# Encoder chain: four attentions, Fourier mixing, local attention, mixture of experts

A Trainium2 kernel in raw Bass, and a series of changes to it. Each change is traced through the code, then its result is given.

The kernel keeps activations as 128 features by 2048 tokens in SBUF and runs normalisations, Fourier mixing, several attention variants, feed-forward and mixture-of-experts layers over four chunks of 512 tokens. For each of the attentions `AW`, `AG`, `AL` and `AR`, queries and keys are split into three bf16 parts, stored to DRAM scratch by SP, and loaded back per head group and batch as stacked rows `qst` and `kst`, which lie in the large buffer `stf`. TensorE makes scores and products in PSUM, ScalarE computes exponentials and normalisation factors, VectorE does projections' elementwise work, ReLU scores and residuals, and Pool does the third parts, value copies and memsets. Each engine has its own instruction stream, and counted semaphores are the only order between them. At the start, VectorE zeroes `stf` and sets the epsilon columns, and SP copies a zero block of `stf` into the padding of the key scratch.

## The inputs

The reference program's inputs, by name, type and shape:

~~~text
L0_attn_a_x: float32 [2, 1024, 128]
L0_attn_a_w_in: float32 [384, 128]
L0_attn_a_w_out: float32 [128, 128]
L0_attn_b_norm1_w: float32 [128]
L0_attn_b_norm2_w: float32 [128]
L0_attn_b_g_wq: float32 [128, 128]
L0_attn_b_g_kv_down: float32 [128, 32]
L0_attn_b_g_k_up: float32 [32, 32]
L0_attn_b_g_v_up: float32 [32, 32]
L0_attn_b_g_wo: float32 [128, 128]
L0_attn_b_l_wq: float32 [128, 128]
L0_attn_b_l_wk: float32 [128, 32]
L0_attn_b_l_wv: float32 [128, 32]
L0_attn_b_l_wo: float32 [128, 128]
L0_ffn_w_freq_real: float32 [128, 128]
L0_ffn_w_freq_imag: float32 [128, 128]
L0_ffn_bias: float32 [128]
L1_attn_a_W: float32 [128, 128]
L1_attn_a_b: float32 [128]
L1_attn_b_sf_w: float32 [128, 128]
L1_attn_b_sf_b: float32 [128]
L1_attn_b_mask: float32 [128, 128]
L1_attn_b_wq: float32 [128, 128]
L1_attn_b_bq: float32 [128]
L1_attn_b_wk: float32 [128, 128]
L1_attn_b_bk: float32 [128]
L1_attn_b_wv: float32 [128, 128]
L1_attn_b_bv: float32 [128]
L1_attn_b_wo: float32 [128, 128]
L1_attn_b_bo: float32 [128]
L1_attn_b_ff1_w: float32 [512, 128]
L1_attn_b_ff1_b: float32 [512]
L1_attn_b_ff2_w: float32 [128, 512]
L1_attn_b_ff2_b: float32 [128]
L1_attn_b_g1: float32 [128]
L1_attn_b_b1: float32 [128]
L1_attn_b_g2: float32 [128]
L1_attn_b_b2: float32 [128]
L1_attn_b_g3: float32 [128]
L1_attn_b_b3: float32 [128]
L1_ffn_input_ids: int32 [2, 64]
L1_ffn_gate_w: float32 [16, 128]
L1_ffn_gate_b: float32 [16]
L1_ffn_w13: float32 [16, 128, 128]
L1_ffn_w2: float32 [16, 128, 64]
L1_ffn_w13_s: float32 [128, 128]
L1_ffn_w2_s: float32 [128, 64]
~~~

## The kernel

This version passes the check below. Parts that the changes do not touch are left out, as marked.

~~~python
from contextlib import ExitStack
import numpy as np
import concourse.bass as bass
from concourse import mybir
F32 = mybir.dt.float32
BF16 = mybir.dt.bfloat16
BF16_NP = mybir.dt.np(BF16)
ALU = mybir.AluOpType
ACT = mybir.ActivationFunctionType
AX = mybir.AxisListType
B, S, E = 2, 1024, 128
T = B * S
CH = 512
NC = T // CH
CB = S // CH
P = 128
H, D = 16, E // 16
KVH = 4
G = 4
NG = H // G
KT = S // P
VW = 2 * D
ROWS = 9 * D
PAD = 64
SL = S + PAD
XROWS = 16
WIN_A, WIN_L = 64, 32
W_A, W_L = P + WIN_A, P + WIN_L
NEG = -1e30
SCALE = float(1.0 / np.sqrt(np.float32(D)))
NE, INTER, TOPK = 16, 64, 4
ROUTE = 2.5
NPAIR = NE // 2
FF = 4 * E
NORMS = 13
LANE = 20
AW, AG, AL, AR = 0, 1, 2, 3
GQA = (False, True, True, False)
ROPE = (False, True, True, False)
U_AW, U_F0, U_AG, U_AL, U_F1, U_LOC, U_M0, U_SF, U_AR, U_FF, U_M1 = range(11)
R_AW, R_AG, R_AL, R_LOC, R_AR = range(5)
RECIP_OF = {AW: R_AW, AG: R_AG, AL: R_AL, AR: R_AR}
WCOLS = [
    ("a_wq", 128), ("a_wk", 128), ("a_wv", 128), ("a_wo", 128),
    ("g_wq", 128), ("g_wqr", 128), ("g_wo", 128), ("g_kvd", 128), ("g_kup", 32), ("g_kupr", 32), ("g_vup", 32),
    ("l_wq", 128), ("l_wqr", 128), ("l_wk", 32), ("l_wkr", 32), ("l_wv", 32), ("l_wo", 128),
    ("f_re", 128), ("f_im", 128), ("loc_w", 128),
    ("sf_w", 128), ("sf_m", 128), ("r_wq", 128), ("r_wk", 128), ("r_wv", 128), ("r_wo", 128), ("r_bv", 128),
    ("ff1", FF), ("ff2", FF), ("gate_w", NE), ("gate_b", NE),
    ("w_gate", NPAIR * 128 + INTER), ("w_up", NPAIR * 128 + INTER), ("w_down", NPAIR * 128 + 128),
]
VCOLS = ["n1", "n2", "f_b", "loc_b", "sf_b", "r_bq", "r_bk", "r_bo", "ff1_b0", "ff1_b1", "ff1_b2", "ff1_b3",
         "ff2_b", "g1", "b1", "g2", "b2", "g3", "b3"]
CCOLS = [("dft_c", 128), ("dft_s", 128), ("dft_ns", 128), ("idft_c", 128), ("idft_ns", 128), ("ident", 128),
         ("center", 128), ("mean", 128), ("ones", 128), ("head_q", 128), ("head_k", 32), ("offdiag", 128),
         ("near", P * (2 * KT - 1))]
BCOLS = [("ident", 128), ("band_q", 2 * W_A), ("band_a", 2 * W_A), ("band_l", 2 * W_L), ("causal", 128),
# ... lines 58 to 64 left out
WAT, WN = columns(WCOLS)
CAT, CN = columns(CCOLS)
BAT, BN = columns(BCOLS)
VAT = {name: i for i, name in enumerate(VCOLS)}
def build(nc, xt, wp, vp, cp, bp, rope_q, rope_k, bias_q, bias_k, out):
    ctx = ExitStack()
    with ctx:
        def sb(name, shape, dt):
            return ctx.enter_context(nc.sbuf_tensor(name, shape, dt))
        def sem(name):
            return ctx.enter_context(nc.semaphore(name))
# ... lines 76 to 115 left out
        cparts = stf[:, 2 * T:2 * T + 768].bitcast(BF16).rearrange("p (t i e) -> p t i e", i=3, e=32)
        shared = work[:, 12 * CH:14 * CH].rearrange("p (m s) -> p m s", m=2)
        ffh = work[:, 0:8 * CH].rearrange("p (m k s) -> p m k s", m=2, k=4)
        ps = ctx.enter_context(nc.psum_tensor("ps", [P, 8, CH], F32))
        def bank(i):
            return ps[:, i, :]
        def two(i):
            return ps[:, i:i + 2, :].rearrange("p a s -> p (a s)")
        def w_(name, rows=P):
            a, b = WAT[name]
            return wsb[0:rows, a:b]
        def c_(name, rows=P):
            a, b = CAT[name]
            return csb[0:rows, a:b]
        def b_(name):
            a, b = BAT[name]
            return bsb[:, a:b]
        def v_(name, rows=P):
            return vsb[0:rows, VAT[name]:VAT[name] + 1]
        def ch(t, c):
            return t[:, c * CH:(c + 1) * CH]
        scr_q = nc.dram_tensor("scr_q", (B, NG, 3, D, G * S), BF16, kind="Internal").ap()
        scr_k = nc.dram_tensor("scr_k", (B, NG, 3, D, G * SL), BF16, kind="Internal").ap()
        scr_kg = nc.dram_tensor("scr_kg", (B, KVH, 3, D, SL), BF16, kind="Internal").ap()
        scr_o = nc.dram_tensor("scr_o", (NG, P, T), F32, kind="Internal").ap()
        s_x = sem("x_loaded")
        s_w = sem("weights_loaded")
        s_cst = sem("constants_loaded")
        s_rope = sem("rope_loaded")
        s_set = sem("memory_set")
        s_zero = sem("stack_rows_zeroed")
        s_fa = sem("fourier_a")
        s_fb = sem("fourier_b")
        n_cen = sem("norm_centered")
        n_sq = sem("norm_squared")
        n_var = sem("norm_variance")
        n_ln = sem("norm_log")
        n_r = sem("norm_factor")
        n_half = sem("norm_scaled")
        n_z = sem("norm_done")
        s_lin = sem("layer_out")
        s_res = sem("residual_done")
# ... lines 158 to 215 left out
        A = []
# ... lines 217 to 248 left out
        N_OF = {AW: 0, AG: 3, AL: 4, AR: 10}
# ... lines 250 to 252 left out
        def outputs(u, c):
            return 4 * (u - (u > U_LOC)) + c + 1
        def spread_bank(c, j):
            return 4 + (c + 1 + (c + j) % 2) % 4
        ROUTE_STEPS = 16
# ... lines 258 to 263 left out
        LAG = (1, 2, 2, 1)
        MAX_AFTER = (2, 2, 2, 2, 2, 2, 2, 2)
        STEPS = 6
        UNITS = 5 * G + 1
        @block.sync
        def _(sp):
            for c in range(NC):
                sp.dma_start(ch(x, c), xt[:, c * CH:(c + 1) * CH]).then_inc(s_x, 16)
            sp.dma_start(csb[:], cp).then_inc(s_cst, 16)
            sp.dma_start(bsb[:], bp).then_inc(s_cst, 16)
            sp.dma_start(vsb[:], vp).then_inc(s_cst, 16)
            half = WAT["g_wq"][0]
            sp.dma_start(wsb[:, 0:half], wp[:, 0:half]).then_inc(s_w, 16)
# ... lines 277 to 280 left out
            def store_parts(a, b):
                for i in range(3):
                    for t in range(2):
                        rows = KVH * D if t and GQA[a] else P
                        dst = scr_q if t == 0 else (scr_kg if GQA[a] else scr_k)
                        done = 8 * a + 2 * (CB * b + CB - 1) + t + 1
                        sp.wait_ge([p_1, p_2, p_3][i], done)
                        if dst is scr_kg:
                            to = dst[b, :, i].rearrange("g d s -> d g s")[:, :, PAD:SL]
                        else:
                            to = dst[b, :, i].rearrange("g d (h s) -> g (d h) s", h=G)
                            if t:
                                to = to[:, :, PAD:SL]
                        sp.dma_start(to, wbf[0:rows, t, b, i]).then_inc(s_scr[b], 16)
                sp.wait_ge(s_scr[b], 16 * 6 * (a + 1))
            def load_stacks(a, g, b):
                q = A[a]
                parts = scr_q[b, bass.ds(g, 1)].rearrange("g i d s -> (g i) d s")
                for i in range(3):
                    sp.dma_start(qst[3 * D * i:3 * D * (i + 1), b].rearrange("p h s -> p (h s)"),
                                 parts[i:i + 1].broadcast_to([3, D, G * S])).then_inc(q["stack"][b], 16)
                nh = 1 if GQA[a] else G
                parts = (scr_kg if GQA[a] else scr_k)[b, bass.ds(g, 1)].rearrange("g j d s -> g (j d) s")
                sp.dma_start(kst[0:ROWS, b, 0:nh, :].rearrange("p h s -> p (h s)"),
                             parts.broadcast_to([3, 3 * D, nh * SL])).then_inc(q["stack"][b], 16)
                if a == AW:
                    sp.dma_start(qst[ROWS:ROWS + XROWS, b], bias_q[:, bass.ds(G * g, G), :])\
                      .then_inc(q["stack"][b], 16)
                    sp.dma_start(kst[ROWS:ROWS + XROWS, b], bias_k[:, bass.ds(G * g, G), :])\
                      .then_inc(q["stack"][b], 16)
            def load_max(g, b):
                sp.wait_ge(w_n, 4 * (2 * g + b + 1))
                for i in range(3):
                    r = ROWS + XROWS - 3 + i
                    sp.dma_start(qst[r:r + 1, b].rearrange("p g s -> p (g s)"), mxp[:, b, i, :]).then_inc(w_l[b], 16)
            def store_out(a, g, b, last):
                q = A[a]
                sp.wait_ge(q["oev"][b], g + 2)
                if last:
                    for k, t in ((1, dt_), (0, ot)):
                        for g4 in range(G):
                            to = D * (G * g + g4)
                            sp.dma_start(t[to:to + D, b * S:(b + 1) * S],
                                         oev[32 * g4 + k * D:32 * g4 + (k + 1) * D, b, :])\
                              .then_inc((s_ol if k == 0 else s_dl)[b], 16)
                    return
                sp.dma_start(scr_o[bass.ds(g, 1), :, b * S:(b + 1) * S].rearrange("g p s -> (g p) s"),
                             oev[:, b, :]).then_inc(q["st"][b], 16)
            def attention(a):
                q = A[a]
                for b in range(B):
                    sp.sem_inc(q["st"][b], 16)
                if a != AW:
                    sp.wait_ge(s_zero, a)
                for b in range(B):
                    store_parts(a, b)
                    load_stacks(a, 0, b)
                if a == AW:
                    load_max(0, 0)
                def body(g, last):
                    for b in range(B):
                        if not last:
                            if a in (AW, AL):
                                sp.wait_ge(q["unit"][1], 8 * g + 4 * b + 4)
                            else:
                                sp.wait_ge(q["unit"][2], 14 * g + 7 * b + 7)
                            load_stacks(a, g + 1, b)
                        if a == AW and not (last and b == B - 1):
                            load_max(g + (b + 1) // B, (b + 1) % B)
                        store_out(a, g, b, last)
                with sp.Fori(0, NG - 1) as g:
                    body(g, False)
                for b in range(B):
                    sp.wait_ge(q["st"][b], 16 * NG)
                    for k, t in ((1, dt_), (0, ot)):
                        src = scr_o[0:NG - 1].rearrange("g (q r) s -> (g q) r s", q=G)
                        sp.dma_start(t[0:G * D * (NG - 1), b * S:(b + 1) * S],
                                     src[:, k * D:(k + 1) * D, b * S:(b + 1) * S])\
                          .then_inc((s_ol if k == 0 else s_dl)[b], 16)
                body(NG - 1, True)
            sp.wait_ge(s_set, 1)
            zeros = stf[0:B * NG * 3 * D // 2, 0:G * PAD].bitcast(BF16)
            sp.dma_start(scr_k.rearrange("b g i d (h s) -> (b g i d h) s", h=G)[:, 0:PAD], zeros).then_inc(s_pad, 16)
            sp.dma_start(scr_kg.rearrange("b g i d s -> (b g i d) s")[:, 0:PAD],
                         zeros[:, 0:2 * PAD]).then_inc(s_pad, 16)
# ... lines 366 to 378 left out
        def _(pool):
            def rest_of(a):
                def third(m):
                    k = 8 * a + m
                    c, t = m // 2, m % 2
                    r = KVH * D if t and GQA[a] else P
                    pool.wait_ge(p_2, k + 1)
                    part = wbf[0:r, t, c // CB, :, (c % CB) * CH:(c % CB + 1) * CH]
                    nc.gpsimd.tensor_tensor(part[:, 2], rem[0:r, t], part[:, 1], ALU.subtract).then_inc(p_3, 1)
                for m in range(2 * NC + LAG[a]):
                    if ROPE[a] and m < 2 * NC:
                        k, kr, t = 8 * a + m, 8 * a + m - 8, m % 2
                        r = KVH * D if t else P
                        pool.wait_ge(p_r, kr + 1)
                        if m >= 2:
                            pool.wait_ge(p_1, k - 1)
                            pool.wait_ge(p_r1, k - 1)
                        nc.gpsimd.tensor_tensor(qf[0:r, t], rope_t[0:r, t, 0], rope_t[0:r, t, 2], ALU.mult)\
                            .then_inc(p_fn, 1)
                    if m >= LAG[a]:
                        third(m - LAG[a])
            def group_values(a):
                q = A[a]
                pool.wait_ge(p_vf, 4 * (a + 1))
                pool.wait_ge(p_3, 8 * (a + 1))
                nvh, nh = (1, 1) if GQA[a] else (G, G)
                with pool.Fori(0, NG) as g:
                    for b in range(B):
                        pool.wait_ge(q["oev"][b], g + 1)
                        nc.gpsimd.tensor_copy(vg[:, b, :, 0:nh, :],
                                              vf[:, b * KT:(b + 1) * KT, bass.ds(nvh * g, nvh), :])\
                            .then_inc(q["vg"][b], 1)
            def reciprocal(i):
                for c in range(NC):
                    d = ch(dloc if i == R_LOC else dt_, c)
                    pool.wait_ge(d_0, 4 * i + c + 1)
                    nc.gpsimd.tensor_tensor(rcp[:, 1, c], d, rcp[:, 0, c], ALU.mult).then_inc(d_u, 1)
            def attention(a):
                if a != AW:
                    pool.wait_ge(s_res, 4 * {AG: U_AW, AL: U_AG, AR: U_M0}[a] + 4)
                    nc.gpsimd.memset(stf[64:P, :], 0.0).then_inc(s_zero, 1)
                    pool.wait_ge(s_zero, a)
                rest_of(a)
                group_values(a)
                reciprocal(RECIP_OF[a])
            def moe_layer(i):
                pool.wait_ge(s_res, 4 * (U_LOC, U_AR)[i] + 4)
                nc.gpsimd.memset(cparts, 0.0).then_inc(m_z, 1)
                pool.wait_ge(m_z, 2 * i + 1)
                nc.gpsimd.memset(comb[96:P, :], 0.0).then_inc(m_z, 1)
                pool.wait_ge(m_z, 2 * i + 2)
                for c in range(NC + 1):
                    k = NC * i + c
                    if c < NC:
                        pool.wait_ge(e_a, k + 1)
                        if c >= 2:
                            pool.wait_ge(e_y, k - 1)
                            pool.wait_ge(e_x, k - 1)
                        nc.gpsimd.tensor_tensor(moe[0:INTER, 5, c % 2], moe[0:INTER, 3, c % 2],
                                                moe[0:INTER, 4, c % 2], ALU.mult).then_inc(e_m, 1)
                    if c:
                        pool.wait_ge(e_m, min(k + 1, NC * i + NC))
                        pool.wait_ge(e_o, k)
                        nc.gpsimd.tensor_tensor(ch(x, c - 1), ch(x, c - 1), shared[:, (c - 1) % 2], ALU.add)\
                            .then_inc(e_x, 1)
            pool.wait_ge(s_cst, 48)
            attention(AW)
            attention(AG)
            attention(AL)
            for v in range(B * KT):
                t = v % KT
                blk = work[:, (4 + v % 2) * S + t * P:(4 + v % 2) * S + (t + 1) * P]
                pool.wait_ge(l_e, v + 1)
                nc.gpsimd.tensor_tensor(blk, blk, c_("offdiag"), ALU.mult).then_inc(l_p, 1)
            reciprocal(R_LOC)
            moe_layer(0)
            attention(AR)
            moe_layer(1)
        @block.scalar
        def _(act):
            def norm(n):
                src, _, kind, _, _, _ = nrm(n)
                for c in range(NC):
                    i = 4 * n + c
                    if kind == "ln":
                        act.wait_ge(n_cen, i + 1 - 4 * (n > 3) - 4 * (n > 4))
                        nc.scalar.activation(nsq[:, c], bank(c), ACT.Square).then_inc(n_sq, 1)
                    else:
                        wait_source(act, n, c)
                        nc.scalar.activation(nsq[:, c], ch(src, c), ACT.Square).then_inc(n_sq, 1)
                e = eps[:, 0:1] if kind == "ln" else eps[:, 1:2]
                for c in range(NC):
                    i = 4 * n + c
                    act.wait_ge(n_var, i + 1)
                    nc.scalar.activation(nrr[:, c], bank(4 + c), ACT.Ln, bias=e).then_inc(n_ln, 1)
                    act.wait_ge(n_ln, i + 1)
                    nc.scalar.activation(nrr[:, c], nrr[:, c], ACT.Exp, scale=-0.5).then_inc(n_r, 1)
# ... lines 476 to 519 left out
            def band_soft(a):
                q = A[a]
                w = W_A if a == AW else W_L
                parts_are_stored(a)
                for i in range(2):
                    act.sem_inc(q["soft"][i], 1)
                with act.Fori(0, NG) as g:
                    for b in range(B):
                        for st in range(2):
                            act.wait_ge(q["pv"][st], 2 * g + b + 1)
                            for g4 in range(G):
                                k = G * st + g4
                                act.wait_ge(q["unit"][k % 2], 8 * g + 4 * b + k // 2 + 1)
                                src = ps[:, 2 * (k % 2):2 * (k % 2) + 2, 0:2 * w]
                                dst = prob[:, st, g4].rearrange("p (a s) -> p a s", a=2)[:, :, 0:2 * w]
                                nc.scalar.activation(dst, src, ACT.Exp, scale=SCALE).then_inc(q["soft"][k % 2], 1)
# ... lines 536 to 571 left out
            def moe_layer(i):
                act.wait_ge(m_log, i + 1)
                nc.scalar.activation(rt[:, 0:16 * NE], bank(7)[:, 0:16 * NE], ACT.Exp, scale=-1.0)\
                    .then_inc(m_e, 1)
                for c in range(NC + 1):
                    k = NC * i + c
                    if c < NC:
                        act.wait_ge(e_gu, k + 1)
                        if c >= 2:
                            act.wait_ge(e_m, k - 1)
                        nc.scalar.activation(moe[0:INTER, 3, c % 2], ps[0:INTER, c % 2, :], ACT.Silu)
                        nc.scalar.activation(moe[0:INTER, 4, c % 2], ps[0:INTER, 2 + c % 2, :], ACT.Copy)\
                            .then_inc(e_a, 1)
                    if c:
                        act.wait_ge(e_y, k)
                        if c > 2:
                            act.wait_ge(e_x, k - 2)
                        nc.scalar.activation(shared[:, (c - 1) % 2], bank(4 + c - 1), ACT.Copy).then_inc(e_o, 1)
                for c in range(NC):
                    act.wait_ge(m_t, NC * i + c + 1)
                    nc.scalar.activation(comb[0:96, c * CH:(c + 1) * CH], bank(4 + c)[0:96], ACT.Copy)\
                        .then_inc(m_cs, 1)
                for c in range(NC):
                    for j in range(NPAIR):
                        k = (i * NC + c) * NPAIR + j
                        act.wait_ge(m_gu, k + 1)
                        if k >= 2:
                            act.wait_ge(m_su, k - 1)
                        nc.scalar.activation(moe[:, 0, k % 2], bank(k % 2), ACT.Silu).then_inc(m_sg, 1)
            LOG_EXP = "natural_log_exp_and_others"
            nc.scalar.preload_act_table_set(LOG_EXP)
            act.wait_ge(s_cst, 48)
            act.wait_ge(s_set, 3)
            norm(0)
            parts_of(AW)
            band_soft(AW)
            reciprocal(R_AW)
            norm(1)
            norm(2)
            norm(3)
            parts_of(AG)
            full_soft(AG)
            reciprocal(R_AG)
            norm(4)
            parts_of(AL)
            band_soft(AL)
            reciprocal(R_AL)
            norm(5)
            norm(6)
            for c in range(NC):
                act.wait_ge(l_xt, c + 1)
                nc.scalar.activation(ch(xtr, c), bank(c), ACT.Identity, bias=v_("loc_b")).then_inc(l_xc, 1)
            for v in range(B * KT):
                act.wait_ge(l_w, v + 1)
                nc.scalar.activation(work[:, (2 + v % 2) * S:(3 + v % 2) * S], work[:, (v % 2) * S:(v % 2 + 1) * S],
                                     ACT.Tanh).then_inc(l_th, 1)
                act.wait_ge(l_th, v + 1)
# ... lines 629 to 631 left out
                nc.scalar.activation(work[:, (4 + v % 2) * S:(5 + v % 2) * S],
                                     work[:, (2 + v % 2) * S:(3 + v % 2) * S], ACT.Exp).then_inc(l_e, 1)
            nc.scalar.preload_act_table_set(LOG_EXP)
            reciprocal(R_LOC)
# ... lines 636 to 642 left out
            full_soft(AR)
            reciprocal(R_AR)
            norm(11)
            for c in range(NC):
                for j in range(FF // P):
                    k = 4 * c + j
                    act.wait_ge(f_h, k + 1)
                    if c >= 2:
                        act.wait_ge(s_lin, outputs(U_FF, c - 2))
                    nc.scalar.activation(ffh[:, c % 2, j], bank(j), ACT.Relu,
                                         bias=v_(f"ff1_b{j}")).then_inc(f_r, 1)
            norm(12)
            moe_layer(1)
        @block.vector
        def _(dve):
            nc.vector.memzero(stf[:]).then_inc(s_set, 1)
            nc.vector.memset(eps[:, 0:1], 1e-5).then_inc(s_set, 1)
            nc.vector.memset(eps[:, 1:2], 1e-6).then_inc(s_set, 1)
            nc.vector.memset(vf[:, :, :, D:VW], 1.0).then_inc(s_set, 1)
            nc.vector.memzero(ps[:, 6:8, :]).then_inc(s_set, 1)
            def norm(n):
                src, dst, kind, g, b, _ = nrm(n)
                for c in range(NC):
                    i = 4 * n + c
                    dve.wait_ge(n_r, i + 1)
                    if kind == "rms":
                        nc.vector.scalar_tensor_tensor(out=ch(dst, c), in0=ch(src, c), scalar=v_(g), in1=nrr[:, c],
                                                       op0=ALU.mult, op1=ALU.mult).then_inc(n_z, 1)
                    elif g is None:
                        nc.vector.tensor_tensor(ch(dst, c), bank(c), nrr[:, c], ALU.mult).then_inc(n_z, 1)
                    else:
                        nc.vector.scalar_tensor_tensor(out=ch(dst, c), in0=bank(c), scalar=v_(g), in1=nrr[:, c],
                                                       op0=ALU.mult, op1=ALU.mult).then_inc(n_half, 1)
                        dve.wait_ge(n_half, 4 * (n - 9) + c + 1)
                        nc.vector.tensor_scalar(ch(dst, c), ch(dst, c), v_(b), None, ALU.add).then_inc(n_z, 1)
            def residual(u, dst, c, bias=None, src=None):
                dve.wait_ge(s_lin, outputs(u, c))
                last = u in (U_AL, U_FF)
                if bias is None:
                    ins = nc.vector.tensor_tensor(ch(dst, c), bank(4 + c), ch(dst, c), ALU.add)
                else:
                    ins = nc.vector.scalar_tensor_tensor(out=ch(dst, c), in0=bank(4 + c), scalar=v_(bias),
                                                         in1=ch(dst, c), op0=ALU.add, op1=ALU.add)
                if not last:
                    ins.then_inc(s_res, 1)
                    return
                ins.then_inc(s_mid, 1)
                dve.wait_ge(s_mid, (4 if u == U_FF else 0) + c + 1)
                nc.vector.tensor_tensor(ch(x, c), ch(x, c), ch(h, c), ALU.add).then_inc(s_res, 1)
            def project(a):
                nvh = KVH if GQA[a] else H
                def rotary(m):
                    k, kr, c, t = 8 * a + m, 8 * a + m - 8, m // 2, m % 2
                    r = KVH * D if t else P
                    tab = ropek if t else ropeq
                    cols = slice((c % CB) * CH, (c % CB + 1) * CH)
                    rt_ = rope_t[0:r, t]
                    dve.wait_ge(p_mm, k + 1)
                    if m == 0:
                        dve.wait_ge(s_rope, 32 * a)
                    if m >= 2:
                        dve.wait_ge(p_fn, kr - 1)
                    nc.vector.tensor_tensor(rt_[:, 0], ps[0:r, 2 * (m % 3), :], tab[:, 0, cols], ALU.mult)
                    nc.vector.tensor_tensor(rt_[:, 1], ps[0:r, 2 * (m % 3) + 1, :], tab[:, 1, cols], ALU.mult)\
                        .then_inc(p_t, 1)
                    dve.wait_ge(p_t, kr + 1)
                    nc.vector.tensor_tensor(rt_[:, 0], rt_[:, 0], rt_[:, 1], ALU.add).then_inc(p_rot, 1)
                def float_copy(m):
                    c, t = m // 2, m % 2
                    dve.wait_ge(p_mm, 8 * a + m + 1)
                    if m >= 2:
                        dve.wait_ge(p_r1, 8 * a + m - 1)
                    if a == AR:
                        ins = nc.vector.tensor_scalar(qf[:, t], bank(c + 4 * t), v_("r_bk" if t else "r_bq"), None,
                                                      ALU.add)
                    else:
                        ins = nc.vector.tensor_copy(qf[:, t], bank(c + 4 * t))
                    ins.then_inc(p_f, 1)
                def rest(m):
                    k, c, t = 8 * a + m, m // 2, m % 2
                    r = KVH * D if t and GQA[a] else P
                    if not ROPE[a]:
                        dve.wait_ge(p_f, (8 if a == AR else 0) + m + 1)
                    dve.wait_ge(p_1, k + 1)
                    if m >= 2:
                        dve.wait_ge(p_2, k - 1)
                        dve.wait_ge(p_3, k - 1)
                    part = wbf[0:r, t, c // CB, 0, (c % CB) * CH:(c % CB + 1) * CH]
                    nc.vector.tensor_tensor(rem[0:r, t], qf[0:r, t], part, ALU.subtract).then_inc(p_r1, 1)
                def copy_values(c):
                    dve.wait_ge(p_v, 4 * a + c + 1)
                    dst = vf[:, 4 * c:4 * c + 4, 0:nvh, 0:D]
                    src = bank(6 + c % 2 if ROPE[a] else c)[:, 0:4 * nvh * D]\
                        .rearrange("p (t h d) -> p t h d", t=4, d=D)
                    if a == AR:
                        bv = w_("r_bv").rearrange("p (h d) -> p h d", d=D)
                        for tt in range(4):
                            ins = nc.vector.tensor_tensor(dst[:, tt], src[:, tt], bv, ALU.add)
                    else:
                        ins = nc.vector.tensor_copy(dst, src)
                    ins.then_inc(p_vf, 1)
                for m in range(2 * NC + LAG[a]):
                    if m < 2 * NC:
                        rotary(m) if ROPE[a] else float_copy(m)
                    if m >= LAG[a]:
                        rest(m - LAG[a])
                    if m and m % 2 == 0:
                        copy_values(m // 2 - 1)
# ... lines 751 to 755 left out
            def attention_loop(a):
# ... lines 757 to 785 left out
                def relu_units(g, b):
                    for st in range(STEPS):
                        dve.wait_ge(q["pv"][st % 2], 6 * g + 3 * b + st // 2 + 1)
                        for g4 in range(G if st < 5 else 1):
# ... lines 790 to 794 left out
                            nc.vector.tensor_scalar(prob[:, st % 2, g4, lo:S], two(2)[:, lo:S],
                                                    SCALE, 0.0, ALU.mult, ALU.max)\
                                .then_inc(q["soft"][1], 1)
                def body(g, last):
                    for b in range(B):
                        if a == AW and not (last and b == B - 1):
                            maxima(g + (b + 1) // B, (b + 1) % B)
                        if a == AR:
                            relu_units(g, b)
                        copy_out(a, g, b)
# ... lines 805 to 842 left out
                def after():
                    dve.wait_ge(m_d, step[0])
# ... lines 845 to 889 left out
                        if k >= 2:
                            if j != 1:
                                dve.wait_ge(m_y, ((k - 2) // NPAIR) * (NPAIR - 1) + (k - 2) % NPAIR + 1)
                            else:
                                dve.wait_ge(s_lin, outputs((U_M0, U_M1)[i], c - 1))
                        nc.vector.tensor_tensor(moe[:, 1, k % 2], bank(2 + k % 2), moe[:, 0, k % 2], ALU.mult)\
                            .then_inc(m_su, 1)
                        dve.wait_ge(m_su, k + 1)
                        nc.vector.tensor_tensor(moe[:, 2, k % 2], bank(spread_bank(c, j)), moe[:, 1, k % 2],
                                                ALU.mult).then_inc(m_h, 1)
                        if c and j == 1:
                            dve.wait_ge(e_x, NC * i + c)
                            residual(U_M0 if i == 0 else U_M1, x, c - 1)
                dve.wait_ge(e_x, NC * i + NC)
                residual(U_M0 if i == 0 else U_M1, x, NC - 1)
            for k in range(2):
                dve.wait_ge(s_fa, k + 1)
                nc.vector.tensor_copy(work[:, k * 128:(k + 1) * 128], ps[:, k, 0:128]).then_inc(s_fb, 1)
            dve.wait_ge(s_fa, 3)
            nc.vector.tensor_copy(fm[:], ps[:, 2, 0:128]).then_inc(s_fb, 1)
            dve.wait_ge(s_fa, 4)
            nc.vector.tensor_copy(g_kv[:], ps[:, 3, 0:96]).then_inc(s_fb, 1)
            dve.wait_ge(s_w, 32)
            dve.wait_ge(s_cst, 48)
            nc.vector.tensor_tensor(w_("sf_w"), w_("sf_w"), w_("sf_m"), ALU.mult).then_inc(s_fb, 1)
            norm(0)
            project(AW)
            attention_loop(AW)
            attention_end(AW, U_AW, x)
            norm(1)
            for c in range(NC):
                residual(U_F0, x, c, "f_b")
            norm(2)
            norm(3)
            project(AG)
            attention_loop(AG)
            attention_end(AG, U_AG, h)
            norm(4)
            project(AL)
            attention_loop(AL)
            attention_end(AL, U_AL, h)
# ... lines 931 to 989 left out
        def _(pe):
            def mm(o, l, r, start=True, stop=True):
                return nc.tensor.matmul(o, l, r, start=start, stop=stop, skip_group_check=True)
            def norm(n):
                src, _, kind, _, _, _ = nrm(n)
                if kind == "ln":
                    for c in range(NC):
                        wait_source(pe, n, c)
                        mm(bank(c), c_("center"), ch(src, c)).then_inc(n_cen, 1)
                for c in range(NC):
                    pe.wait_ge(n_sq, 4 * n + c + 1)
                    mm(bank(4 + c), c_("mean"), nsq[:, c]).then_inc(n_var, 1)
            def project(a):
                n = N_OF[a]
                if a == AW:
                    wq, wk, wv = [(w_("a_wq"),)], [(w_("a_wk"),)], w_("a_wv")
                if a == AR:
                    wq, wk, wv = [(w_("r_wq"),)], [(w_("r_wk"),)], w_("r_wv")
                if a == AG:
                    wq, wk, wv = [(w_("g_wq"), w_("g_wqr"))], [(g_kv[:, 0:32], g_kv[:, 32:64])], g_kv[:, 64:96]
                if a == AL:
                    wq, wk, wv = [(w_("l_wq"), w_("l_wqr"))], [(w_("l_wk"), w_("l_wkr"))], w_("l_wv")
                r_v = KVH * D if GQA[a] else P
                def values_by_token(c):
                    if ROPE[a]:
                        if c < 2:
                            pe.wait_ge(n_z, 4 * n + 3 + c)
                        else:
                            pe.wait_ge(p_vf, 4 * a + c - 1)
                    else:
                        pe.wait_ge(p_f, (8 if a == AR else 0) + 2 * c + 1)
                    for tt in range(4):
                        ins = mm(bank(6 + c % 2 if ROPE[a] else c)[:, tt * r_v:(tt + 1) * r_v],
                                 z[:, (4 * c + tt) * P:(4 * c + tt + 1) * P], wv)
                    ins.then_inc(p_v, 1)
                for m in range(2 * NC + 1):
                    c, t = m // 2, m % 2
                    kr = 8 * a + m - 8
                    if m < 2 * NC:
                        if t == 0:
                            pe.wait_ge(n_z, 4 * n + c + 1)
                        ws = (wk if t else wq)[0]
                        if ROPE[a]:
                            r = KVH * D if t else P
                            if m >= 3:
                                pe.wait_ge(p_ln, kr - 2)
                            mm(ps[0:r, 2 * (m % 3), :], ws[0], ch(z, c))
                            mm(ps[0:r, 2 * (m % 3) + 1, :], ws[1], ch(z, c)).then_inc(p_mm, 1)
                        else:
                            mm(bank(c + 4 * t), ws[0], ch(z, c)).then_inc(p_mm, 1)
                    if m and t == 0:
                        values_by_token(c - 1)
                    if m and ROPE[a]:
                        u, tu = m - 1, (m - 1) % 2
                        r = KVH * D if tu else P
                        pe.wait_ge(p_sq, kr)
                        mm(ps[0:r, 2 * (u % 3), :], c_("head_k", r) if tu else c_("head_q"), rope_t[0:r, tu, 1])\
                            .then_inc(p_var, 1)
# ... lines 1048 to 1053 left out
            def band_loop(a):
# ... lines 1055 to 1058 left out
                def max_unit(g, b, k):
                    if k == 0:
                        pe.wait_ge(q["stack"][b], 96 * (g + 1))
                    g4, j0 = k // 4, 2 * (k % 4)
                    pe.wait_ge(w_m[k % 2], (16 + 2 * (1 - k % 2)) * g + (8 + 1 - k % 2) * b + k // 2 + 1)
# ... lines 1064 to 1069 left out
                def transposed_maxima(g, b):
                    pe.wait_ge(w_m[0], 18 * g + 9 * b + 8 + 1)
                    pe.wait_ge(w_m[1], 16 * g + 8 * b + 8 + 1)
                    nc.tensor.transpose(bank(4)[0:G * KT, 0:P], mxq[:, b, :], c_("ident")).then_inc(w_t, 1)
                def score_unit(g, b, k):
                    st, g4 = k // G, k % G
# ... lines 1076 to 1086 left out
                def values(g, b, st):
# ... lines 1088 to 1105 left out
                    ins.then_inc(q["pv"][st], 1)
                def body(g, last):
                    for b in range(B):
                        if a == AW:
                            pe.wait_ge(w_l[b], 48 * (g + 1))
                        else:
                            pe.wait_ge(q["stack"][b], 64 * (g + 1))
                        nxt = (g + (b + 1) // B, (b + 1) % B)
                        ahead = a == AW and not (last and b == B - 1)
                        k_max = 0
                        for k in range(2 * G):
                            score_unit(g, b, k)
                            for _ in range(MAX_AFTER[k] if ahead else 0):
                                max_unit(*nxt, k_max)
                                k_max += 1
                        if ahead:
                            transposed_maxima(*nxt)
                        values(g, b, 0)
                        values(g, b, 1)
# ... lines 1125 to 1134 left out
            def full_loop(a):
# ... lines 1136 to 1151 left out
                def values(g, b, st):
# ... lines 1153 to 1165 left out
                    ins.then_inc(q["pv"][st % 2], 1)
                def body(g, last):
                    for b in range(B):
                        if a == AR:
                            pe.wait_ge(q["stack"][b], 64 * (g + 1))
                            scores(g, b, 0)
                        for st in range(STEPS):
                            if st + 1 < STEPS:
                                scores(g, b, st + 1)
                            elif a == AG and not (last and b == B - 1):
                                g_n, b_n = g + (b + 1) // B, (b + 1) % B
                                pe.wait_ge(q["stack"][b_n], 64 * (g_n + 1))
                                scores(g_n, b_n, 0)
                            values(g, b, st)
                if a == AR:
                    with pe.Fori(0, NG) as g:
                        body(g, False)
                    return
                pe.wait_ge(q["stack"][0], 64)
                scores(0, 0, 0)
                with pe.Fori(0, NG - 1) as g:
                    body(g, False)
                body(NG - 1, True)
            def attention_end(a, u, wo):
                i = RECIP_OF[a]
                for c in range(NC):
                    pe.wait_ge(d_o, 4 * i + c + 1)
                    mm(bank(4 + c), w_(wo), ch(ot, c)).then_inc(s_lin, 1)
# ... lines 1194 to 1197 left out
            def moe_layer(i, n):
# ... lines 1199 to 1204 left out
                for c in range(NC + 1):
                    k = NC * i + c
                    if c < NC:
                        if c >= 2:
                            pe.wait_ge(e_a, k - 1)
                        mm(ps[0:INTER, c % 2, :], wg, ch(z, c))
                        mm(ps[0:INTER, 2 + c % 2, :], wu, ch(z, c)).then_inc(e_gu, 1)
                    if c:
                        pe.wait_ge(e_m, k)
# ... lines 1214 to 1240 left out
                pe.wait_ge(m_cs, NC * (i + 1))
                spread(0, 0)
                todo = [(c, j) for c in range(NC) for j in range(NPAIR)]
                for n_, (c, j) in enumerate(todo):
                    if n_ + 1 < len(todo):
                        gate_up(*todo[n_ + 1])
                        spread(*todo[n_ + 1])
                    down(c, j).then_inc(m_y if j < NPAIR - 1 else s_lin, 1)
            pe.wait_ge(s_cst, 48)
            pe.wait_ge(s_w, 32)
            mm(ps[:, 0, 0:128], w_("f_re"), c_("dft_c"), True, False)
            mm(ps[:, 0, 0:128], w_("f_im"), c_("dft_s"), False, True).then_inc(s_fa, 1)
            mm(ps[:, 1, 0:128], w_("f_im"), c_("dft_c"), True, False)
            mm(ps[:, 1, 0:128], w_("f_re"), c_("dft_ns"), False, True).then_inc(s_fa, 1)
            pe.wait_ge(s_fb, 2)
            mm(ps[:, 2, 0:128], work[:, 0:128], c_("idft_c"), True, False)
            mm(ps[:, 2, 0:128], work[:, 128:256], c_("idft_ns"), False, True).then_inc(s_fa, 1)
            a0 = WAT["g_kup"][0]
            mm(ps[:, 3, 0:96], w_("g_kvd", 32), wsb[0:32, a0:a0 + 96]).then_inc(s_fa, 1)
            pe.wait_ge(s_fb, 5)
            pe.wait_ge(s_set, 5)
            norm(0)
            project(AW)
            band_loop(AW)
            attention_end(AW, U_AW, "a_wo")
            norm(1)
            linear(U_F0, 1, fm[:])
            norm(2)
            norm(3)
            project(AG)
            full_loop(AG)
            attention_end(AG, U_AG, "g_wo")
            norm(4)
            project(AL)
            band_loop(AL)
            attention_end(AL, U_AL, "l_wo")
            norm(5)
            linear(U_F1, 5, fm[:])
            norm(6)
            for c in range(NC):
                pe.wait_ge(n_z, 4 * 6 + c + 1)
                mm(bank(c), w_("loc_w"), ch(z, c)).then_inc(l_xt, 1)
                for tt in range(4):
                    t = 4 * c + tt
                    ins = nc.tensor.transpose(bank(4 + c)[:, tt * P:(tt + 1) * P], z[:, t * P:(t + 1) * P],
                                              c_("ident"))
                ins.then_inc(l_tr, 1)
            pe.wait_ge(l_xc, NC)
# ... lines 1289 to 1306 left out
            for c in range(NC):
                if c == 0:
                    pe.wait_ge(l_acc, B * KT)
                    pe.wait_ge(l_w, B * KT)
                mm(bank(c), c_("ones"), ch(dacc, c)).then_inc(l_den, 1)
            norm(7)
            moe_layer(0, 7)
# ... lines 1314 to 1344 left out
    def put(name, v):
        a, b = CAT[name]
        c[0:v.shape[0], a:b] = v
# ... lines 1348 to 1367 left out
def bfloat_constants():
    c = np.zeros((P, BN), np.float32)
    def put(name, v):
        a, b = BAT[name]
        c[0:v.shape[0], a:b] = v
# ... lines 1373 to 1376 left out
    put("band_q", np.tile(np.where(ok, 0.0, NEG), (1, 2)))
    ok = (w - i >= 0) & (w - i <= WIN_A)
    put("band_a", np.tile(np.where(ok, 0.0, NEG), (1, 2)))
    w = np.arange(W_L)[None, :]
    ok = (w - i >= 0) & (w - i < WIN_L)
    put("band_l", np.tile(np.where(ok, 0.0, NEG), (1, 2)))
# ... lines 1383 to 1422 left out
def kernel(**inputs):
# ... lines 1424 to 1431 left out
    def put(name, a):
        lo, hi = WAT[name]
        w[0:a.shape[0], lo:hi] = a
# ... lines 1435 to 1489 left out
    args = [nc.dram_tensor(n, a.shape, mybir.dt.from_np(a.dtype), kind="ExternalInput").ap()
            for n, a in arrays.items()]
    args.append(nc.dram_tensor("out_x", (E, T), F32, kind="ExternalOutput").ap())
# ... lines 1493 to 1496 left out
~~~

## The check

Each version is built for the chip and then run in the instruction-level simulator with its race detector on. The run must end, and the outputs must be finite and agree with the reference within bounds. A version can fail by a data race (a PSUM bank conflict among them), a semaphore race, a deadlock, NaN or inf, wrong values, a read of memory that it has not written, or a refusal by the build. The simulator fills memory that was never written with NaN and refuses most reads of bytes that still belong to an earlier tile.

## Change 1, to the kernel above

~~~diff
--- before.py
+++ after.py
@@ -445,6 +445,7 @@
             attention(AW)
             attention(AG)
             attention(AL)
+            pool.wait_ge(s_cst, 48)
             for v in range(B * KT):
                 t = v % KT
                 blk = work[:, (4 + v % 2) * S + t * P:(4 + v % 2) * S + (t + 1) * P]
@@ -600,10 +601,10 @@
                         nc.scalar.activation(moe[:, 0, k % 2], bank(k % 2), ACT.Silu).then_inc(m_sg, 1)
             LOG_EXP = "natural_log_exp_and_others"
             nc.scalar.preload_act_table_set(LOG_EXP)
-            act.wait_ge(s_cst, 48)
-            act.wait_ge(s_set, 3)
+            act.wait_ge(s_set, 2)
             norm(0)
             parts_of(AW)
+            act.wait_ge(s_cst, 48)
             band_soft(AW)
             reciprocal(R_AW)
             norm(1)
~~~

The change lowers ScalarE's opening `s_set` wait from 3 to 2, moves its `s_cst` wait after `parts_of(AW)`, and adds an `s_cst` wait on the Pool queue before the `offdiag` loop. Two things are to be checked: whether each ScalarE read of `eps` follows the memset of that column, and whether `norm(0)` and `parts_of(AW)` need nothing from the constant loads that other waits do not already order.

VectorE raises `s_set` five times: for `stf`, `eps[:, 0:1]`, `eps[:, 1:2]`, `vf` and `ps[:, 6:8, :]`. The offset in `act.wait_ge(n_cen, i + 1 - 4 * (n > 3) - 4 * (n > 4))` leaves out norms 3 and 4 only, so `norm(0)` is an "ln" norm that uses `eps[:, 0:1]`, and ScalarE's first step in it is to await `n_cen` at 1. TensorE raises `n_cen` in its own `norm(0)`, behind `pe.wait_ge(s_set, 5)`. Both columns are therefore written before ScalarE's first activation, whether its own count is 2 or 3.

`s_cst` receives 16 from each of the `csb`, `bsb` and `vsb` loads, 48 in all. TensorE's queue opens with `pe.wait_ge(s_cst, 48)`, ahead of the same `n_cen` matmul. By the Trainium skill's PSUM page, an increment attached to a matmul fires on its completion. So all of ScalarE's `norm(0)` and the `parts_of(AW)` behind it follow the three loads.

Pool already awaits 48 before `attention(AW)`, so its added wait passes at once.

Verdict: it passes the check.

Result: the version passed the check.

## Change 2, to the kernel above

~~~diff
--- before.py
+++ after.py
@@ -293,19 +293,22 @@
                                 to = to[:, :, PAD:SL]
                         sp.dma_start(to, wbf[0:rows, t, b, i]).then_inc(s_scr[b], 16)
                 sp.wait_ge(s_scr[b], 16 * 6 * (a + 1))
-            def load_stacks(a, g, b):
+            def load_q(a, g, b):
                 q = A[a]
                 parts = scr_q[b, bass.ds(g, 1)].rearrange("g i d s -> (g i) d s")
                 for i in range(3):
                     sp.dma_start(qst[3 * D * i:3 * D * (i + 1), b].rearrange("p h s -> p (h s)"),
                                  parts[i:i + 1].broadcast_to([3, D, G * S])).then_inc(q["stack"][b], 16)
+                if a == AW:
+                    sp.dma_start(qst[ROWS:ROWS + XROWS, b], bias_q[:, bass.ds(G * g, G), :])\
+                      .then_inc(q["stack"][b], 16)
+            def load_k(a, g, b):
+                q = A[a]
                 nh = 1 if GQA[a] else G
                 parts = (scr_kg if GQA[a] else scr_k)[b, bass.ds(g, 1)].rearrange("g j d s -> g (j d) s")
                 sp.dma_start(kst[0:ROWS, b, 0:nh, :].rearrange("p h s -> p (h s)"),
                              parts.broadcast_to([3, 3 * D, nh * SL])).then_inc(q["stack"][b], 16)
                 if a == AW:
-                    sp.dma_start(qst[ROWS:ROWS + XROWS, b], bias_q[:, bass.ds(G * g, G), :])\
-                      .then_inc(q["stack"][b], 16)
                     sp.dma_start(kst[ROWS:ROWS + XROWS, b], bias_k[:, bass.ds(G * g, G), :])\
                       .then_inc(q["stack"][b], 16)
             def load_max(g, b):
@@ -334,7 +337,8 @@
                     sp.wait_ge(s_zero, a)
                 for b in range(B):
                     store_parts(a, b)
-                    load_stacks(a, 0, b)
+                    load_q(a, 0, b)
+                    load_k(a, 0, b)
                 if a == AW:
                     load_max(0, 0)
                 def body(g, last):
@@ -344,9 +348,11 @@
                                 sp.wait_ge(q["unit"][1], 8 * g + 4 * b + 4)
                             else:
                                 sp.wait_ge(q["unit"][2], 14 * g + 7 * b + 7)
-                            load_stacks(a, g + 1, b)
+                            load_q(a, g + 1, b)
                         if a == AW and not (last and b == B - 1):
                             load_max(g + (b + 1) // B, (b + 1) % B)
+                        if not last:
+                            load_k(a, g + 1, b)
                         store_out(a, g, b, last)
                 with sp.Fori(0, NG - 1) as g:
                     body(g, False)
~~~

The change splits `load_stacks` into `load_q` and `load_k`, and inside the loop issues `load_k` after `load_max` instead of before it. Two things are to be checked: whether the `w_n` wait in `load_max` can be met without the `load_k` now queued behind it, and whether `q["stack"][b]` reaches each awaited count only when that group's `qst` and `kst` rows have landed.

In `body(g, last)` the call `load_max(g + (b + 1) // B, (b + 1) % B)` serves the other batch. For `b` = 0 it awaits the maxima of (g, 1), which TensorE's `max_unit` starts once `q["stack"][1]` reaches 96 * (g + 1). Those loads were queued in the previous trip, or before the loop for g = 0. For `b` = 1 it awaits the maxima of (g + 1, 0), whose `load_q` and `load_k` were both issued in the `b` = 0 step of the same trip. The `load_k` behind each `load_max` is of batch `b`, so the `w_n` count that this `load_max` awaits does not depend on it.

For `AW`, `load_q` issues 3 + 1 DMAs and `load_k` 1 + 1: six times 16 is 96. Elsewhere they are 3 + 1 = 4, giving 64. The next group's loads of `b` follow the `q["unit"]` wait, and those scores follow the 96 or 64 of the current group, so groups never mix in one count. The same wait precedes both halves, so old `qst` and `kst` rows have been read. The bias rows keep one writer ahead of `load_max`.

Verdict: it passes the check.

Result: the version passed the check.

## Change 3, on top of change 1

~~~diff
--- before.py
+++ after.py
@@ -445,7 +445,6 @@
             attention(AW)
             attention(AG)
             attention(AL)
-            pool.wait_ge(s_cst, 48)
             for v in range(B * KT):
                 t = v % KT
                 blk = work[:, (4 + v % 2) * S + t * P:(4 + v % 2) * S + (t + 1) * P]
@@ -656,7 +655,6 @@
             moe_layer(1)
         @block.vector
         def _(dve):
-            nc.vector.memzero(stf[:]).then_inc(s_set, 1)
             nc.vector.memset(eps[:, 0:1], 1e-5).then_inc(s_set, 1)
             nc.vector.memset(eps[:, 1:2], 1e-6).then_inc(s_set, 1)
             nc.vector.memset(vf[:, :, :, D:VW], 1.0).then_inc(s_set, 1)
@@ -903,9 +901,11 @@
                             residual(U_M0 if i == 0 else U_M1, x, c - 1)
                 dve.wait_ge(e_x, NC * i + NC)
                 residual(U_M0 if i == 0 else U_M1, x, NC - 1)
+            norm(0)
+            project(AW)
             for k in range(2):
                 dve.wait_ge(s_fa, k + 1)
-                nc.vector.tensor_copy(work[:, k * 128:(k + 1) * 128], ps[:, k, 0:128]).then_inc(s_fb, 1)
+                nc.vector.tensor_copy(nsq[:, k, 0:128], ps[:, k, 0:128]).then_inc(s_fb, 1)
             dve.wait_ge(s_fa, 3)
             nc.vector.tensor_copy(fm[:], ps[:, 2, 0:128]).then_inc(s_fb, 1)
             dve.wait_ge(s_fa, 4)
~~~

The change drops Pool's later `s_cst` wait and VectorE's `stf` memzero, adds VectorE calls of `norm(0)` and `project(AW)` before the Fourier copies, and sends two copies to `nsq`. Two things are to be checked: whether the `s_set` and `s_fb` counts TensorE awaits before its `norm(0)` can be reached, and whether the third Fourier product reads the buffer those copies fill.

With the memzero gone, VectorE raises `s_set` four times: for the two `eps` columns, `vf` and `ps[:, 6:8, :]`. TensorE's `pe.wait_ge(s_set, 5)` cannot be met. It stops even earlier, at `pe.wait_ge(s_fb, 2)`. The copies that raise `s_fb` now stand behind VectorE's `norm(0)`, which awaits `n_r`. ScalarE gives that only after `n_cen`, and TensorE raises `n_cen` in its own `norm(0)`, behind the `s_fb` wait. That circle is closed at `s_fb` 0.

The third product still reads `work[:, 0:128]` and `work[:, 128:256]`, while the copies go to `nsq`. It would read the wrong buffer, but the circle stops TensorE first.

SP is outside the circle. Its `sp.wait_ge(s_set, 1)` used to mean that `stf` was zeroed; now the first `eps` memset satisfies it. SP then copies `zeros`, which is `stf[0:96, 0:256]` seen as bf16, into `scr_k`. Nothing has written those bytes. This DMA can go ahead while the other engines are stuck, so the read of unwritten `stf` comes before the deadlock shows.

Verdict: it reads memory that it has not written, or goes out of bounds.

Result: the version read memory that it had not written, or went out of bounds.

~~~text
RuntimeError: Attempt to read data for sbuf tensor stf (id: 25) accessed memory that's uninitialized
~~~
